# A change to a kernel

A Trainium2 kernel in Tile for eight cores. Each change is traced through the code before it is run; then its result is given, and at the end why.

## The kernel

This version passes the check below. Lines that stand in the diff are not repeated here, as marked.

~~~python
import concourse.bass as bass
import concourse.tile as tile
from concourse import mybir
from concourse.libnrt import (
    PhysicalAddress,
    get_dma_mask_from_physical,
    logical_to_physical_core_id,
)
F32 = mybir.dt.float32
BF = mybir.dt.bfloat16
I32 = mybir.dt.int32
U32 = mybir.dt.uint32
ALU = mybir.AluOpType
ACT = mybir.ActivationFunctionType
ENG = mybir.EngineType
EPS = 1e-5
def input_shard_spec():
    b = ("core_a", "core_b")
    spec = {"L0_attn_x": (b, None, None), "L0_c": (b, None)}
    for n in ("wq", "wk", "wv", "wg"):
        spec["L0_attn_" + n] = (None, "hbm")
    for n in ("bq", "bk", "bv", "bg", "gn_w", "gn_b", "gamma"):
        spec["L0_attn_" + n] = ("hbm",)
    return spec
def kernel(tc, ins, outs):
    nc = tc.nc
    A = {k.replace("L0_", "").replace("attn_", "").replace("ffn_", "f_"): v[:] for k, v in ins.items()}
    out = outs[0][:]
    pid = nc.partition_id()
    hh = pid % 2
    with (
        tc.sbuf_pool(name="cst", bufs=1) as cst,
        tc.sbuf_pool(name="wts", bufs=1) as wts,
# ... lines 34 to 222 stand in the diff
                    else:
# ... lines 224 to 233 stand in the diff
                    for i in range(4):
# ... lines 235 to 242 stand in the diff
                        nc.tensor.matmul(pr[:, cs], sb_[:, c - 1, :], qd[:, cs], start=True, stop=False)
# ... lines 244 to 276 stand in the diff
                pst = pp.tile([128, 2], F32, name="pst", tag="pp")
                nc.tensor.matmul(pst[:], bda[:], mv2[:], start=True, stop=True)
                gm = act.tile([128, 2], F32, name="gm")
                nc.vector.tensor_copy(gm[:], pst[:])
                ab = act.tile([128, 3], F32, name="ab")
# ... lines 282 to 287 stand in the diff
                nc.scalar.activation(rn[:, 0:256], pr[:, 0:256], ACT.Identity, bias=ab[:, 1:2], scale=ab[:, 0:1])
# ... lines 289 to 294 stand in the diff
                    pa = PhysicalAddress.from_phys(pp_, node_id=arm.node_id_4)
                    mask = get_dma_mask_from_physical(arm.pa.phys, pp_)
# ... lines 297 to 307 stand in the diff
                tc.manual_schedule(engines={ENG.PE}),
            ):
                st3 = act.tile([128, 2, 6], F32, name="st3")
                mv3 = act.tile([128, 2, 2], F32, name="mv3")
                rs3 = act.tile([128, 2], F32, name="rs3")
                xn2 = act.tile([128, 2, 256], BF, name="xn2")
                h2T = act.tile([128, 2, 256], BF, name="h2T")
                pt2 = pq2.tile([128, 2, 256], BF, name="pt2")
                for t in range(2):
                    nc.vector.bn_stats(st3[:, t, :], x1[:, t, :])
                    nc.vector.bn_aggr(mv3[:, t, :], st3[:, t, :])
                    nc.vector.tensor_scalar(rs3[:, t:t + 1], mv3[:, t, 1:2], EPS, None, ALU.add)
                    nc.gpsimd.tensor_tensor(rs3[:, t:t + 1], rs3[:, t:t + 1], mhalf[:, 0:1], ALU.pow)
                    nc.vector.tensor_scalar(xn2[:, t, :], x1[:, t, :], mv3[:, t, 0:1], rs3[:, t:t + 1], ALU.subtract, ALU.mult)
                    for k in range(2):
                        nc.tensor.transpose(pt2[:, k, t * 128:(t + 1) * 128], xn2[:, t, k * 128:(k + 1) * 128], ident[:])
                for k in range(2):
                    nc.scalar.activation(h2T[:, k, :], pt2[:, k, :], ACT.Identity, bias=modc[:, 4 + k:5 + k], scale=modc[:, 6 + k:7 + k])
                pl = pq2.tile([128, 2, 8], F32, name="pl")
                for t in range(2):
                    for k in range(2):
                        nc.tensor.matmul(pl[:, t, :], h2T[:, k, t * 128:(t + 1) * 128], gk[:, k, :], start=(k == 0), stop=(k == 1))
                lg = act.tile([128, 2, 8], F32, name="lg")
                nc.vector.tensor_copy(lg[:], pl[:])
                m8 = act.tile([128, 2, 8], F32, name="m8")
                i8 = act.tile([128, 2, 8], U32, name="i8")
                for t in range(2):
                    nc.vector.max(m8[:, t, :], lg[:, t, :])
                    nc.vector.max_index(i8[:, t, :], m8[:, t, :], lg[:, t, :])
                i8f = act.tile([128, 2, 2], F32, name="i8f")
                nc.vector.tensor_copy(i8f[:], i8[:, :, 0:2])
                dm = act.tile([128, 2], F32, name="dm")
                nc.vector.tensor_tensor(dm[:], m8[:, :, 0], m8[:, :, 1], ALU.subtract)
                th = act.tile([128, 2], F32, name="th")
                nc.scalar.activation(th[:], dm[:], ACT.Tanh, scale=0.5)
                w12 = act.tile([128, 2, 2], F32, name="w12")
                nc.vector.tensor_scalar(w12[:, :, 0], th[:], 0.5, 0.5, ALU.mult, ALU.add)
                nc.vector.tensor_scalar(w12[:, :, 1], th[:], -0.5, 0.5, ALU.mult, ALU.add)
                eq = act.tile([128, 2, 2, 8], F32, name="eq")
                for t in range(2):
                    nc.vector.tensor_tensor(eq[:, t], it8[:].unsqueeze(1).to_broadcast([128, 2, 8]),
                                            i8f[:, t, :].unsqueeze(2).to_broadcast([128, 2, 8]), ALU.is_equal)
                    nc.vector.tensor_tensor(eq[:, t], eq[:, t], w12[:, t, :].unsqueeze(2).to_broadcast([128, 2, 8]), ALU.mult)
                comb = act.tile([128, 2, 8], F32, name="comb")
                nc.vector.tensor_tensor(comb[:], eq[:, :, 0, :], eq[:, :, 1, :], ALU.add)
                acc = act.tile([128, 2, 256], F32, name="acc")
                for e in range(8):
                    inter = rot.tile([128, 4, 256], BF, name="inter")
                    for g in range(2):
                        p0 = pq1.tile([128, 2, 256], F32, name="p0")
                        p1 = pq1.tile([128, 2, 256], F32, name="p1")
                        for w, p in ((w0, p0), (w1, p1)):
                            for j in range(2):
                                m = (2 * g + j) * 128
                                for k in range(2):
                                    nc.tensor.matmul(p[:, j, :], w[:, e, k, m:m + 128], h2T[:, k, :], start=(k == 0), stop=(k == 1))
                        s0 = rot.tile([128, 2, 256], BF, name="s0")
                        nc.scalar.activation(s0[:], p0[:], ACT.Silu)
                        nc.vector.tensor_tensor(inter[:, 2 * g:2 * g + 2, :], p1[:], s0[:], ALU.mult)
                    py = pq2.tile([128, 2, 256], F32, name="py")
                    for t in range(2):
                        for m in range(4):
                            nc.tensor.matmul(py[:, t, :], inter[:, m, t * 128:(t + 1) * 128], w2[:, e, m, :], start=(m == 0), stop=(m == 3))
                        if e == 0:
                            nc.vector.tensor_scalar(acc[:, t, :], py[:, t, :], comb[:, t, e:e + 1], None, ALU.mult)
                        else:
                            nc.vector.scalar_tensor_tensor(acc[:, t, :], py[:, t, :], comb[:, t, e:e + 1], acc[:, t, :], ALU.mult, ALU.add)
                for t in range(2):
                    nc.vector.tensor_tensor(acc[:, t, :], acc[:, t, :], gab[:, 256:512], ALU.mult)
                    nc.vector.tensor_tensor(ob[:, t * 256:(t + 1) * 256], acc[:, t, :], x1[:, t, :], ALU.add)
            for arm in tc.SwitchCoreId([ENG.Pool]):
                me = arm.logical % 8
                root = arm.logical - me
                def m_of(r):
                    return get_dma_mask_from_physical(logical_to_physical_core_id(root + r, arm.node_id_4),
                                                      logical_to_physical_core_id(root, arm.node_id_4))
                pa = PhysicalAddress.from_phys(logical_to_physical_core_id(root, arm.node_id_4), node_id=arm.node_id_4)
                cc.remote_dma(F[:, me, :], ob[:], remote_sem=cc.sems[1], pid=pa.pnc, routing_id=pa.rid, dma_engine_mask=m_of(me))
                if me == 0:
                    cc.wait_inc(cc.sems[1], sum(bin(m_of(r)).count("1") for r in range(8)), acquire=[F[:]])
        ov = out.rearrange("b s d -> (b s) d").rearrange("(r t p) d -> p r t d", t=2, p=128)
        for r in range(4):
            (nc.sync if r % 2 else nc.scalar).dma_start(
                ov[:, 2 * r:2 * r + 2], F[:, 2 * r:2 * r + 2, :].rearrange("p r (t d) -> p r t d", t=2))
~~~

## The check

Each version is built for the chip and then run in the instruction-level simulator with its race detector on. The run must end, and the outputs must be finite and agree with the reference within bounds. A version can fail by a data race, a semaphore race, a deadlock, NaN or inf, wrong values, a read of memory that it has not written, or a refusal by the build. The simulator fills memory that was never written with NaN and refuses most reads of bytes that still belong to an earlier tile. Tile gives a tile its slot at its first write; tiles of one tag take their slots in the order in which the code first writes them, while other ready work may be reordered; a deadlock over slots is found when the kernel is built.

## Change 1, to the kernel above

~~~diff
--- before.py
+++ after.py
@@ -34,189 +34,201 @@
         tc.sbuf_pool(name="act", bufs=1) as act,
         tc.sbuf_pool(name="rot", bufs=2) as rot,
     ):
-        xb = act.tile([128, 4, 256], BF, name="xb")
-        xv = A["x"][0].rearrange("(t p) d -> p t d", p=128)
-        for h in range(2):
-            nc.sync.dma_start(xb[:, 2 * h:2 * h + 2, :], xv[:, 2 * h:2 * h + 2, :])
-        cT = cst.tile([128, 2], BF, name="cT")
-        nc.scalar.dma_start(cT[:], A["c"].rearrange("o (k p) -> p (o k)", p=128), allow_slow_non_contiguous=True)
-        wmod = wts.tile([128, 2, 1536], BF, name="wmod")
-        wmv = A["wmod"].rearrange("(k p) n -> p k n", p=128)
-        nc.scalar.dma_start(wmod[:, :, 0:512], wmv[:, :, 0:512])
-        wqT = wts.tile([128, 2, 128], BF, name="wqT")
-        wkv = wts.tile([128, 2, 256], BF, name="wkv")
-        wgT = wts.tile([128, 2, 128], BF, name="wgT")
         def wview(n):
             return A[n].rearrange("(k p) n -> p k n", p=128)
-        nc.sync.dma_start(wkv[:, :, 0:128], wview("wk"))
-        nc.sync.dma_start(wqT[:], wview("wq"))
-        nc.sync.dma_start(wkv[:, :, 128:256], wview("wv"))
-        nc.sync.dma_start(wgT[:], wview("wg"))
-        gcol = cst.tile([128, 1], BF, name="gcol")
-        growb = cst.tile([128, 8], BF, name="growb")
-        nc.gpsimd.dma_start(growb[:], A["gamma"].partition_broadcast(128))
-        gsrc = A["gamma"]
-        nc.gpsimd.dma_start(gcol[:], bass.AP(gsrc.tensor, gsrc.offset, [[1, 8], [0, 16], [1, 1]]),
-                            allow_slow_non_contiguous=True)
-        cols = cst.tile([128, 5], BF, name="cols")
-        for i, n in enumerate(("bq", "bk", "bg", "gn_w", "gn_b")):
-            nc.gpsimd.dma_start(cols[:, i:i + 1], A[n].rearrange("(p o) -> p o", o=1), allow_slow_non_contiguous=True)
-        brow = cst.tile([128, 256], BF, name="brow")
-        nc.vector.memset(brow[:], 0.0)
-        nc.gpsimd.dma_start(brow[0:1, 0:128], A["bk"].rearrange("(o n) -> o n", o=1))
-        nc.gpsimd.dma_start(brow[0:1, 128:256], A["bv"].rearrange("(o n) -> o n", o=1))
-        nc.sync.dma_start(wmod[:, :, 512:1536], wmv[:, :, 512:1536])
-        wo = wts.tile([128, 2, 256], BF, name="wo")
-        nc.sync.dma_start(wo[:, 0, :], A["wo"][bass.ds(hh * 128, 128), :])
-        nc.sync.dma_start(wo[:, 1, :], A["wo"][bass.ds(128 - hh * 128, 128), :])
-        xo = act.tile([128, 2, 256], BF, name="xo")
-        nc.sync.dma_start(xo[:], A["x"][0, bass.ds(hh * 256, 256), :].rearrange("(t p) d -> p t d", p=128))
-        bob = cst.tile([128, 256], BF, name="bob")
-        nc.gpsimd.dma_start(bob[:], A["bo"].partition_broadcast(128))
-        gk = wts.tile([128, 2, 8], BF, name="gk")
-        nc.gpsimd.dma_start(gk[:], A["f_gate_kernel"].rearrange("(k p) n -> p k n", p=128))
-        w0 = wts.tile([128, 8, 2, 512], BF, name="w0")
-        w1 = wts.tile([128, 8, 2, 512], BF, name="w1")
-        w2 = wts.tile([128, 8, 4, 256], BF, name="w2")
-        for e in range(8):
-            nc.sync.dma_start(w0[:, e], A["f_w0_kernel"][e].rearrange("(k p) n -> p k n", p=128))
-            nc.sync.dma_start(w1[:, e], A["f_w1_kernel"][e].rearrange("(k p) n -> p k n", p=128))
-            nc.sync.dma_start(w2[:, e], A["f_wo_kernel"][e].rearrange("(k p) n -> p k n", p=128))
-        ident = cst.tile([128, 128], BF, name="ident")
-        nc.vector.memset(ident[:], 1.0)
-        nc.gpsimd.affine_select(out=ident[:], in_=ident[:], pattern=[[1, 128]], compare_op=ALU.is_equal,
-                                fill=0.0, base=0, channel_multiplier=-1)
-        ones = cst.tile([128, 128], BF, name="ones")
-        nc.vector.memset(ones[:], 1.0)
-        bd = cst.tile([128, 128], BF, name="bd")
-        bda = cst.tile([128, 128], F32, name="bda")
-        for t, v in ((bd, 1.0), (bda, -1.0 / 16.0)):
-            tv = t[:].rearrange("p (a b) -> p a b", b=16)
-            nc.vector.memset(t[:], v)
-            nc.gpsimd.affine_select(out=tv, in_=tv, pattern=[[-16, 8], [0, 16]], compare_op=ALU.is_ge,
-                                    fill=0.0, base=0, channel_multiplier=1)
-            nc.gpsimd.affine_select(out=tv, in_=tv, pattern=[[16, 8], [0, 16]], compare_op=ALU.is_ge,
-                                    fill=0.0, base=15, channel_multiplier=-1)
-        mpar = cst.tile([128, 2], F32, name="mpar")
-        ipar = cst.tile([128, 2], I32, name="ipar")
-        nc.gpsimd.iota(ipar[:], pattern=[[0, 2]], base=0, channel_multiplier=1)
-        nc.vector.tensor_scalar(ipar[:], ipar[:], 4, 1, ALU.logical_shift_right, ALU.bitwise_and)
-        nc.vector.tensor_copy(mpar[:, 1:2], ipar[:, 0:1])
-        nc.vector.tensor_scalar(mpar[:, 0:1], mpar[:, 1:2], -1.0, 1.0, ALU.mult, ALU.add)
-        mhalf = cst.tile([128, 2], F32, name="mhalf")
-        nc.vector.memset(mhalf[:], -0.5)
-        it8 = cst.tile([128, 8], F32, name="it8")
-        nc.gpsimd.iota(it8[:], pattern=[[1, 8]], base=0, channel_multiplier=0, allow_small_or_imprecise_dtypes=True)
-        colf = cst.tile([128, 5], F32, name="colf")
-        nc.vector.tensor_copy(colf[:], cols[:])
-        gcf = cst.tile([128, 1], F32, name="gcf")
-        nc.vector.tensor_copy(gcf[:], gcol[:])
-        grf = cst.tile([128, 8], F32, name="grf")
-        nc.vector.tensor_copy(grf[:], growb[:])
-        D = cst.tile([128, 8, 128], BF, name="D")
-        gsc = cst.tile([128, 8, 128], F32, name="gsc")
-        nc.vector.tensor_copy(gsc[:], grf[:].unsqueeze(2).to_broadcast([128, 8, 128]))
-        nc.vector.memset(gsc[:, :, 0:1], 0.0)
-        idr = cst.tile([128, 8, 128], F32, name="idr")
-        nc.vector.memset(idr[:], 1.0)
-        nc.gpsimd.affine_select(out=idr[:], in_=idr[:], pattern=[[0, 8], [1, 128]], compare_op=ALU.is_equal,
-                                fill=0.0, base=0, channel_multiplier=-1)
-        nc.vector.tensor_tensor_scan(D[:].rearrange("p h n -> p (h n)"), gsc[:].rearrange("p h n -> p (h n)"),
-                                     idr[:].rearrange("p h n -> p (h n)"), 0.0, ALU.mult, ALU.add)
-        Dq = cst.tile([128, 128], F32, name="Dq")
-        zr = cst.tile([128, 128], F32, name="zr")
-        nc.vector.memset(zr[:], 0.0)
-        gcb = cst.tile([128, 128], F32, name="gcb")
-        nc.vector.tensor_copy(gcb[:], gcf[:].to_broadcast([128, 128]))
-        nc.vector.tensor_tensor_scan(Dq[:], gcb[:], zr[:], 1.0, ALU.mult, ALU.add)
-        dk8 = D[:, :, 127]
-        g128 = Dq[:, 127:128]
-        bqe = cst.tile([128, 2], F32, name="bqe")
-        nc.vector.tensor_scalar(bqe[:], mpar[:], colf[:, 0:1], None, ALU.mult)
-        vb = act.tile([128, 4, 8 * 128 + 128], BF, name="vb")
-        nc.gpsimd.memset(vb[:], 0.0)
-        F = act.tile([128, 8, 512], BF, name="F")
-        nc.gpsimd.memset(F[:], 0.0)
-        Gr = act.tile([128, 256], BF, name="Gr")
-        G = act.tile([128, 512], BF, name="G")
-        ob = act.tile([128, 512], BF, name="ob")
-        def vdiag(c):
-            base = vb[:, c, :]
-            return base[:, 0:8 * 144].rearrange("p (h x) -> p h x", x=144)[:, :, 0:16]
-        x1 = act.tile([128, 2, 256], F32, name="x1")
+        with tc.manual_schedule():
+            growb = cst.tile([128, 8], BF, name="growb")
+            nc.scalar.dma_start(growb[:], A["gamma"].partition_broadcast(128))
+            cT = cst.tile([128, 2], BF, name="cT")
+            nc.scalar.dma_start(cT[:], A["c"].rearrange("o (k p) -> p (o k)", p=128), allow_slow_non_contiguous=True)
+            wmod = wts.tile([128, 2, 1536], BF, name="wmod")
+            wmv = A["wmod"].rearrange("(k p) n -> p k n", p=128)
+            nc.scalar.dma_start(wmod[:, :, 0:512], wmv[:, :, 0:512])
+            xb = act.tile([128, 4, 256], BF, name="xb")
+            xv = A["x"][0].rearrange("(t p) d -> p t d", p=128)
+            for h in range(2):
+                nc.sync.dma_start(xb[:, 2 * h:2 * h + 2, :], xv[:, 2 * h:2 * h + 2, :])
+            wqT = wts.tile([128, 2, 128], BF, name="wqT")
+            wkv = wts.tile([128, 2, 256], BF, name="wkv")
+            wgT = wts.tile([128, 2, 128], BF, name="wgT")
+            nc.sync.dma_start(wkv[:, :, 0:128], wview("wk"))
+            nc.sync.dma_start(wqT[:], wview("wq"))
+            nc.sync.dma_start(wkv[:, :, 128:256], wview("wv"))
+            nc.sync.dma_start(wgT[:], wview("wg"))
+            brow = cst.tile([128, 256], BF, name="brow")
+            nc.vector.memset(brow[:].bitcast(U32), 0)
+            nc.sync.dma_start(brow[0:1, 0:128], A["bk"].rearrange("(o n) -> o n", o=1))
+            nc.sync.dma_start(brow[0:1, 128:256], A["bv"].rearrange("(o n) -> o n", o=1))
+            nc.sync.dma_start(wmod[:, :, 512:1536], wmv[:, :, 512:1536])
+            wo = wts.tile([128, 2, 256], BF, name="wo")
+            nc.sync.dma_start(wo[:, 0, :], A["wo"][bass.ds(hh * 128, 128), :])
+            nc.sync.dma_start(wo[:, 1, :], A["wo"][bass.ds(128 - hh * 128, 128), :])
+            xo = act.tile([128, 2, 256], BF, name="xo")
+            nc.sync.dma_start(xo[:], A["x"][0, bass.ds(hh * 256, 256), :].rearrange("(t p) d -> p t d", p=128))
+            w0 = wts.tile([128, 8, 2, 512], BF, name="w0")
+            w1 = wts.tile([128, 8, 2, 512], BF, name="w1")
+            w2 = wts.tile([128, 8, 4, 256], BF, name="w2")
+            bob = cst.tile([128, 256], BF, name="bob")
+            gk = wts.tile([128, 2, 8], BF, name="gk")
+            nc.vector.memset(bob[:].bitcast(U32), 0)
+            nc.sync.dma_start(bob[0:1, :], A["bo"].rearrange("(o n) -> o n", o=1))
+            nc.sync.dma_start(gk[:], A["f_gate_kernel"].rearrange("(k p) n -> p k n", p=128))
+            for e in range(8):
+                nc.sync.dma_start(w0[:, e], A["f_w0_kernel"][e].rearrange("(k p) n -> p k n", p=128))
+                nc.sync.dma_start(w1[:, e], A["f_w1_kernel"][e].rearrange("(k p) n -> p k n", p=128))
+                nc.sync.dma_start(w2[:, e], A["f_wo_kernel"][e].rearrange("(k p) n -> p k n", p=128))
+            idr = cst.tile([128, 8, 128], BF, name="idr")
+            nc.vector.memset(idr[:].rearrange("p h n -> p (h n)").bitcast(U32), 0x3F803F80)
+            ident = cst.tile([128, 128], BF, name="ident")
+            nc.vector.memset(ident[:], 1.0)
+            ones = cst.tile([128, 128], BF, name="ones")
+            nc.vector.memset(ones[:], 1.0)
+            nc.gpsimd.affine_select(out=idr[:], in_=idr[:], pattern=[[0, 8], [1, 128]], compare_op=ALU.is_equal,
+                                    fill=0.0, base=0, channel_multiplier=-1)
+            nc.gpsimd.affine_select(out=ident[:], in_=ident[:], pattern=[[1, 128]], compare_op=ALU.is_equal,
+                                    fill=0.0, base=0, channel_multiplier=-1)
+            ipar = cst.tile([128, 2], I32, name="ipar")
+            nc.gpsimd.iota(ipar[:], pattern=[[0, 2]], base=0, channel_multiplier=1)
+            cols = cst.tile([128, 6], BF, name="cols")
+            gsrc = A["gamma"]
+            for i, n in enumerate(("bq", "bk", "bg", "gn_w", "gn_b")):
+                nc.gpsimd.dma_start(cols[:, i:i + 1], A[n].rearrange("(p o) -> p o", o=1), allow_slow_non_contiguous=True)
+                if i == 1:
+                    nc.gpsimd.dma_start(cols[:, 5:6], bass.AP(gsrc.tensor, gsrc.offset, [[1, 8], [0, 16], [1, 1]]),
+                                        allow_slow_non_contiguous=True)
+            mhalf = cst.tile([128, 2], F32, name="mhalf")
+            nc.vector.memset(mhalf[:], -0.5)
+            it8 = cst.tile([128, 8], F32, name="it8")
+            nc.gpsimd.iota(it8[:], pattern=[[1, 8]], base=0, channel_multiplier=0, allow_small_or_imprecise_dtypes=True)
+            bd = cst.tile([128, 128], BF, name="bd")
+            nc.vector.memset(bd[:], 1.0)
+            bda = cst.tile([128, 128], F32, name="bda")
+            nc.vector.memset(bda[:], -1.0 / 16.0)
+            zr = cst.tile([128, 128], F32, name="zr")
+            nc.vector.memset(zr[:], 0.0)
+            vb = act.tile([128, 4, 8 * 128 + 128], BF, name="vb")
+            nc.vector.memset(vb[:, 0, :].bitcast(U32), 0)
+            Gr = act.tile([128, 256], BF, name="Gr")
+            G = act.tile([128, 512], BF, name="G")
+            ob = act.tile([128, 512], BF, name="ob")
+            F = act.tile([128, 8, 512], BF, name="F")
+            x1 = act.tile([128, 2, 256], F32, name="x1")
+            mpar = cst.tile([128, 2], F32, name="mpar")
+            nc.vector.tensor_scalar(ipar[:], ipar[:], 4, 1, ALU.logical_shift_right, ALU.bitwise_and)
+            nc.vector.tensor_copy(mpar[:, 1:2], ipar[:, 0:1])
+            nc.vector.tensor_scalar(mpar[:, 0:1], mpar[:, 1:2], -1.0, 1.0, ALU.mult, ALU.add)
+            D = cst.tile([128, 8, 128], BF, name="D")
+            gsc = cst.tile([128, 8, 128], BF, name="gsc")
+            sc = cst.tile([128, 2], BF, name="sc")
+            nc.scalar.activation(sc[:], cT[:], ACT.Silu)
+            def dscan(hs):
+                nc.vector.tensor_copy(gsc[:, hs, :], growb[:, hs].unsqueeze(2).to_broadcast([128, 4, 128]))
+                nc.vector.memset(gsc[:, hs, 0:1], 0.0)
+                nc.vector.tensor_tensor_scan(D[:, hs].rearrange("p h n -> p (h n)"), gsc[:, hs].rearrange("p h n -> p (h n)"),
+                                             idr[:, hs].rearrange("p h n -> p (h n)"), 0.0, ALU.mult, ALU.add)
+            dscan(slice(0, 4))
+            st = act.tile([128, 4, 6], F32, name="st")
+            mv = act.tile([128, 4, 2], F32, name="mv")
+            rs = act.tile([128, 4], F32, name="rs")
+            xn = act.tile([128, 4, 256], BF, name="xn")
+            for t in range(4):
+                nc.vector.bn_stats(st[:, t, :], xb[:, t, :])
+                nc.vector.bn_aggr(mv[:, t, :], st[:, t, :])
+                if t % 2:
+                    ts = slice(t - 1, t + 1)
+                    nc.vector.tensor_scalar(rs[:, ts], mv[:, ts, 1], EPS, None, ALU.add)
+                    nc.gpsimd.tensor_tensor(rs[:, ts], rs[:, ts], mhalf[:], ALU.pow)
+            nc.gpsimd.memset(F[:].rearrange("p r n -> p (r n)").bitcast(U32), 0)
+            scb = cst.tile([128, 2, 128], BF, name="scb")
+            nc.vector.tensor_copy(scb[:], sc[:].unsqueeze(2).to_broadcast([128, 2, 128]))
+            modc = cst.tile([128, 8], F32, name="modc")
+            def sel(t):
+                tv = t[:].rearrange("p (a b) -> p a b", b=16)
+                nc.gpsimd.affine_select(out=tv, in_=tv, pattern=[[-16, 8], [0, 16]], compare_op=ALU.is_ge,
+                                        fill=0.0, base=0, channel_multiplier=1)
+                nc.gpsimd.affine_select(out=tv, in_=tv, pattern=[[16, 8], [0, 16]], compare_op=ALU.is_ge,
+                                        fill=0.0, base=15, channel_multiplier=-1)
+            def vdiag(c):
+                return vb[:, c, 0:8 * 144].rearrange("p (h x) -> p h x", x=144)[:, :, 0:16]
+            dk8 = D[:, :, 127]
+            Dq = cst.tile([128, 128], F32, name="Dq")
+            g128 = Dq[:, 127:128]
+            colf = cst.tile([128, 6], F32, name="colf")
+            bqe = cst.tile([128, 2], F32, name="bqe")
+            hT = act.tile([128, 2, 512], BF, name="hT")
+            qeo = act.tile([128, 2, 512], BF, name="qeo")
+            qT = act.tile([128, 512], BF, name="qT")
+            qd = act.tile([128, 512], BF, name="qd")
+            kT = act.tile([128, 512], BF, name="kT")
+            gT = act.tile([128, 512], BF, name="gT")
+            kd = act.tile([128, 4, 128], BF, name="kd")
+            sb_ = act.tile([128, 3, 128], BF, name="sb_")
+            st2 = act.tile([128, 4, 6], F32, name="st2")
+            gab = act.tile([128, 512], F32, name="gab")
+            gsg = act.tile([128, 512], F32, name="gsg")
+            wos = wts.tile([128, 2, 256], BF, name="wos")
+            bog = act.tile([128, 256], BF, name="bog")
         with tc.collective(replica_groups=[list(range(8))], shared_outs=[Gr[:], F[:]], sems=2) as cc:
             with (
                 tc.psum_pool(name="ps1", bufs=1) as ps1,
-                tc.psum_pool(name="pp", bufs=2) as pp,
-                tc.manual_schedule(engines={ENG.PE}),
+                tc.psum_pool(name="pp", bufs=3) as pp,
+                tc.manual_schedule(),
             ):
-                sc = cst.tile([128, 2], BF, name="sc")
-                nc.scalar.activation(sc[:], cT[:], ACT.Silu)
-                scb = cst.tile([128, 2, 128], BF, name="scb")
-                nc.vector.tensor_copy(scb[:], sc[:].unsqueeze(2).to_broadcast([128, 2, 128]))
-                st = act.tile([128, 4, 6], F32, name="st")
-                mv = act.tile([128, 4, 2], F32, name="mv")
-                rs = act.tile([128, 4], F32, name="rs")
-                xn = act.tile([128, 4, 256], BF, name="xn")
-                for t in range(4):
-                    nc.vector.bn_stats(st[:, t, :], xb[:, t, :])
-                    nc.vector.bn_aggr(mv[:, t, :], st[:, t, :])
-                    if t % 2:
-                        ts = slice(t - 1, t + 1)
-                        nc.vector.tensor_scalar(rs[:, ts], mv[:, ts, 1], EPS, None, ALU.add)
-                        nc.gpsimd.tensor_tensor(rs[:, ts], rs[:, ts], mhalf[:], ALU.pow)
-                        for u in (t - 1, t):
-                            nc.vector.tensor_scalar(xn[:, u, :], xb[:, u, :], mv[:, u, 0:1], rs[:, u:u + 1], ALU.subtract, ALU.mult)
-                pm = pp.tile([128, 8], F32, name="pm", tag="pp")
-                modc = cst.tile([128, 8], F32, name="modc")
+                psc = ps1.tile([128, 4, 512], F32, name="psc")
+                am = [rot.tile([128, 8, 128], BF, name="am%d" % c, tag="am") for c in range(4)]
+                s3 = [rot.tile([128, 256], BF, name="s3%d" % c, tag="s3") for c in range(4)]
                 def modcols(j0, offs):
+                    pm = pp.tile([128, 4], F32, name="pm%d" % j0, tag="pp")
                     for j, off in enumerate(offs):
                         for k in range(2):
-                            nc.tensor.matmul(pm[:, j0 + j:j0 + j + 1], wmod[:, k, off:off + 128], sc[:, k:k + 1],
+                            nc.tensor.matmul(pm[:, j:j + 1], wmod[:, k, off:off + 128], sc[:, k:k + 1],
                                              start=(k == 0), stop=(k == 1))
+                    nc.vector.tensor_copy(modc[:, j0:j0 + 2], pm[:, 0:2])
+                    nc.vector.tensor_scalar_add(modc[:, j0 + 2:j0 + 4], pm[:, 2:4], 1.0)
+                for i in range(9):
+                    nc.tensor.matmul(psc[:, i % 4, 0:256].rearrange("p (a n) -> p a n", a=2), ones[:],
+                                     ones[:].unsqueeze(1).to_broadcast([128, 2, 128]), start=True, stop=True)
                 modcols(0, (0, 128, 256, 384))
-                nc.vector.tensor_copy(modc[:, 0:2], pm[:, 0:2])
-                nc.vector.tensor_scalar_add(modc[:, 2:4], pm[:, 2:4], 1.0)
-                hT = act.tile([128, 2, 512], BF, name="hT")
-                qeo = act.tile([128, 2, 512], BF, name="qeo")
-                qd = act.tile([128, 512], BF, name="qd")
-                kT = act.tile([128, 512], BF, name="kT")
-                gT = act.tile([128, 512], BF, name="gT")
-                kd = act.tile([128, 4, 128], BF, name="kd")
-                for h in range(2):
-                    hs = slice(h * 256, h * 256 + 256)
-                    pt = pp.tile([128, 2, 256], BF, name="pt", tag="pt")
+                hs_ = [slice(0, 256), slice(256, 512)]
+                def norm(h):
+                    for u in (2 * h, 2 * h + 1):
+                        nc.vector.tensor_scalar(xn[:, u, :], xb[:, u, :], mv[:, u, 0:1], rs[:, u:u + 1], ALU.subtract, ALU.mult)
+                def transp(h):
+                    pt = pp.tile([128, 2, 256], BF, name="pt%d" % h, tag="pp")
                     for t in range(2):
                         for k in range(2):
                             nc.tensor.transpose(pt[:, k, t * 128:(t + 1) * 128], xn[:, 2 * h + t, k * 128:(k + 1) * 128], ident[:])
-                    for k in range(2):
-                        nc.scalar.activation(hT[:, k, hs], pt[:, k, :], ACT.Identity, bias=modc[:, k:k + 1], scale=modc[:, 2 + k:3 + k])
-                    pk = pp.tile([128, 256], F32, name="pk", tag="pp")
-                    for k in range(2):
-                        nc.tensor.matmul(pk[:], wkv[:, k, 0:128], hT[:, k, hs], start=(k == 0), stop=(k == 1))
-                    nc.scalar.activation(kT[:, hs], pk[:], ACT.Identity, bias=colf[:, 1:2])
-                    pq = pp.tile([128, 256], F32, name="pq", tag="pp")
-                    for k in range(2):
-                        nc.tensor.matmul(pq[:], wqT[:, k, :], hT[:, k, hs], start=(k == 0), stop=(k == 1))
+                    nc.scalar.activation(hT[:, 0, hs_[h]], pt[:, 0, :], ACT.Identity, bias=modc[:, 0:1], scale=modc[:, 2:3])
+                    nc.vector.tensor_scalar(hT[:, 1, hs_[h]], pt[:, 1, :], modc[:, 3:4], modc[:, 1:2], ALU.mult, ALU.add)
+                def projk(h):
+                    pk = pp.tile([128, 256], F32, name="pk%d" % h, tag="pp")
+                    for k in range(2):
+                        nc.tensor.matmul(pk[:], wkv[:, k, 0:128], hT[:, k, hs_[h]], start=(k == 0), stop=(k == 1))
+                    nc.vector.tensor_scalar(kT[:, hs_[h]], pk[:], colf[:, 1:2], None, ALU.add)
+                def projq(h):
+                    pq = pp.tile([128, 256], F32, name="pq%d" % h, tag="pp")
+                    for k in range(2):
+                        nc.tensor.matmul(pq[:], wqT[:, k, :], hT[:, k, hs_[h]], start=(k == 0), stop=(k == 1))
                     for par in range(2):
-                        nc.scalar.activation(qeo[:, par, hs], pq[:], ACT.Identity, bias=bqe[:, par:par + 1], scale=mpar[:, par:par + 1])
-                    nc.vector.scalar_tensor_tensor(qd[:, hs].rearrange("p (c n) -> p c n", n=128), pq[:].rearrange("p (c n) -> p c n", n=128),
+                        nc.scalar.activation(qeo[:, par, hs_[h]], pq[:], ACT.Identity, bias=bqe[:, par:par + 1], scale=mpar[:, par:par + 1])
+                    nc.vector.scalar_tensor_tensor(qd[:, hs_[h]].rearrange("p (c n) -> p c n", n=128), pq[:].rearrange("p (c n) -> p c n", n=128),
                                                    colf[:, 0:1], Dq[:].unsqueeze(1).to_broadcast([128, 2, 128]), ALU.add, ALU.mult)
-                    for c in (2 * h, 2 * h + 1):
-                        pkv = pp.tile([128, 256], F32, name="pkv", tag="pp")
-                        for k in range(2):
-                            nc.tensor.matmul(pkv[:], hT[:, k, c * 128:(c + 1) * 128], wkv[:, k, :], start=(k == 0), stop=False)
-                        nc.tensor.matmul(pkv[:], ones[:], brow[:], start=False, stop=True)
-                        nc.scalar.activation(vdiag(c), pkv[:, 128:256].rearrange("p (h x) -> p h x", x=16), ACT.Copy)
+                def projkv(c):
+                    pkv = pp.tile([128, 256], F32, name="pkv%d" % c, tag="pp")
+                    for k in range(2):
+                        nc.tensor.matmul(pkv[:], hT[:, k, c * 128:(c + 1) * 128], wkv[:, k, :], start=(k == 0), stop=False)
+                    nc.tensor.matmul(pkv[:], ones[:], brow[:], start=False, stop=True)
+                    nc.scalar.activation(vdiag(c), pkv[:, 128:256].rearrange("p (h x) -> p h x", x=16), ACT.Copy)
+                    if c < 3:
                         nc.vector.tensor_tensor(kd[:, c, :].rearrange("p (h x) -> p h x", x=16), pkv[:, 0:128].rearrange("p (h x) -> p h x", x=16),
                                                 dk8.unsqueeze(2).to_broadcast([128, 8, 16]), ALU.mult)
-                    pg = pp.tile([128, 256], F32, name="pg", tag="pp")
-                    for k in range(2):
-                        nc.tensor.matmul(pg[:], wgT[:, k, :], hT[:, k, hs], start=(k == 0), stop=(k == 1))
-                    nc.scalar.activation(gT[:, hs], pg[:], ACT.Silu, bias=colf[:, 2:3])
-                sb_ = act.tile([128, 3, 128], BF, name="sb_")
-                for c in range(3):
-                    pu = pp.tile([128, 128], F32, name="pu", tag="pp")
+                def projg(h):
+                    pg = pp.tile([128, 256], F32, name="pg%d" % h, tag="pp")
+                    for k in range(2):
+                        nc.tensor.matmul(pg[:], wgT[:, k, :], hT[:, k, hs_[h]], start=(k == 0), stop=(k == 1))
+                    nc.scalar.activation(gT[:, hs_[h]], pg[:], ACT.Silu, bias=colf[:, 2:3])
+                def state(c):
+                    pu = pp.tile([128, 128], F32, name="pu%d" % c, tag="pp")
                     nc.tensor.matmul(pu[:], kd[:, c, :], vdiag(c), start=True, stop=True)
                     if c == 0:
                         nc.vector.tensor_tensor(sb_[:, 0, :], pu[:], bd[:], ALU.mult)
@@ -224,10 +236,6 @@
                         um = rot.tile([128, 128], F32, name="um")
                         nc.vector.tensor_tensor(um[:], pu[:], bd[:], ALU.mult)
                         nc.vector.scalar_tensor_tensor(sb_[:, c, :], sb_[:, c - 1, :], g128, um[:], ALU.mult, ALU.add)
-                psc = ps1.tile([128, 4, 512], F32, name="psc")
-                pr = pp.tile([128, 512], F32, name="pr", tag="pt")
-                st2 = act.tile([128, 4, 6], F32, name="st2")
-                am = [rot.tile([128, 8, 128], BF, name="am%d" % c, tag="am") for c in range(4)]
                 def scores(c):
                     cs = slice(c * 128, (c + 1) * 128)
                     o = (c % 2) * 256
@@ -235,8 +243,10 @@
                         r = slice(32 * i, 32 * i + 32)
                         nc.tensor.matmul(psc[:, i, o:o + 256].rearrange("p (a n) -> p a n", a=2), kT[r, cs], qeo[r, :, cs], start=True, stop=True,
                                          tile_position=(32 * i, 0))
-                    nc.vector.tensor_tensor(am[c][:].rearrange("p (i a) n -> p i (a n)", a=2), psc[:, :, o:o + 256],
-                                            D[:].rearrange("p (i a) n -> p i (a n)", a=2), ALU.mult)
+                    nc.scalar.activation(s3[c][:], psc[:, 3, o:o + 256], ACT.Copy)
+                    nc.vector.tensor_tensor(am[c][:, 0:6, :].rearrange("p (i a) n -> p i (a n)", a=2), psc[:, 0:3, o:o + 256],
+                                            D[:, 0:6, :].rearrange("p (i a) n -> p i (a n)", a=2), ALU.mult)
+                    nc.gpsimd.tensor_tensor(am[c][:, 6:8, :].rearrange("p a n -> p (a n)"), s3[c][:], D[:, 6:8, :].rearrange("p a n -> p (a n)"), ALU.mult)
                 def retn(c):
                     cs = slice(c * 128, (c + 1) * 128)
                     if c:
@@ -244,33 +254,48 @@
                     for h in range(8):
                         nc.tensor.matmul(pr[:, cs], vb[:, c, h * 128:(h + 1) * 128], am[c][:, h, :], start=(c == 0 and h == 0), stop=(h == 7))
                     nc.vector.bn_stats(st2[:, c, :], pr[:, cs])
+                pr = ps1.tile([128, 512], F32, name="pr")
+                norm(0)
+                transp(0)
+                norm(1)
+                nc.vector.tensor_copy(colf[:], cols[:])
+                nc.vector.tensor_scalar(bqe[:], mpar[:], colf[:, 0:1], None, ALU.mult)
+                projk(0)
+                nc.vector.tensor_tensor_scan(Dq[:], colf[:, 5:6].to_broadcast([128, 128]), zr[:], 1.0, ALU.mult, ALU.add)
+                projq(0)
+                transp(1)
+                dscan(slice(4, 8))
                 scores(0)
+                projkv(0)
+                nc.vector.memset(vb[:, 1, :].bitcast(U32), 0)
+                sel(bd)
+                projkv(1)
+                projk(1)
+                projq(1)
                 scores(1)
+                state(0)
+                nc.gpsimd.memset(vb[:, 2:4, :].rearrange("p c n -> p (c n)").bitcast(U32), 0)
                 retn(0)
+                projkv(2)
+                projkv(3)
                 scores(2)
+                state(1)
                 retn(1)
+                projg(0)
                 scores(3)
-                retn(2)
-                retn(3)
                 pgm = pp.tile([128, 512], F32, name="pgm", tag="pp")
                 for g, off in enumerate((512, 1280)):
                     for k in range(2):
                         nc.tensor.matmul(pgm[:, g * 256:(g + 1) * 256], scb[:, k, :], wmod[:, k, off:off + 256], start=(k == 0), stop=(k == 1))
-                gab = act.tile([128, 512], F32, name="gab")
-                gsg = act.tile([128, 512], F32, name="gsg")
+                nc.scalar.activation(gab[:], pgm[:], ACT.Abs, scale=2.0)
                 nc.vector.tensor_scalar(gsg[:], pgm[:], 0.0, 0.5, ALU.is_ge, ALU.subtract)
-                nc.scalar.activation(gab[:], pgm[:], ACT.Abs, scale=2.0)
-                nc.gpsimd.tensor_scalar(gab[:], gab[:], 0.5, None, ALU.max)
-                nc.gpsimd.tensor_tensor(gab[:], gab[:], gsg[:], ALU.mult)
-                modcols(4, (768, 896, 1024, 1152))
-                nc.vector.tensor_copy(modc[:, 4:6], pm[:, 4:6])
-                nc.vector.tensor_scalar_add(modc[:, 6:8], pm[:, 6:8], 1.0)
-                wos = wts.tile([128, 2, 256], BF, name="wos")
+                nc.vector.scalar_tensor_tensor(gab[:], gab[:], 0.5, gsg[:], ALU.max, ALU.mult)
+                state(2)
+                sel(bda)
                 nc.gpsimd.tensor_tensor(wos[:], wo[:], gab[:, 0:256].unsqueeze(1).to_broadcast([128, 2, 256]), ALU.mult)
-                xres = act.tile([128, 2, 256], F32, name="xres")
-                bog = act.tile([128, 256], F32, name="bog")
-                nc.gpsimd.tensor_tensor(bog[:], bob[:], gab[:, 0:256], ALU.mult)
-                nc.gpsimd.tensor_tensor(xres[:], xo[:], bog[:].unsqueeze(1).to_broadcast([128, 2, 256]), ALU.add)
+                retn(2)
+                projg(1)
+                retn(3)
                 mv2 = act.tile([128, 2], F32, name="mv2")
                 nc.vector.bn_aggr(mv2[:], st2[:])
                 nc.vector.scalar_tensor_tensor(mv2[:, 1:2], mv2[:, 0:1], mv2[:, 0:1], mv2[:, 1:2], ALU.mult, ALU.add)
@@ -282,6 +307,7 @@
                 nc.vector.scalar_tensor_tensor(ab[:, 2:3], gm[:, 0:1], gm[:, 0:1], gm[:, 1:2], ALU.mult, ALU.add)
                 nc.vector.tensor_scalar(ab[:, 2:3], ab[:, 2:3], -1.0, EPS, ALU.mult, ALU.add)
                 nc.gpsimd.tensor_tensor(ab[:, 2:3], ab[:, 2:3], mhalf[:, 0:1], ALU.pow)
+                nc.gpsimd.tensor_tensor(bog[:], bob[:], gab[:, 0:256], ALU.mult)
                 nc.vector.tensor_tensor(ab[:, 0:1], ab[:, 2:3], colf[:, 3:4], ALU.mult)
                 nc.vector.scalar_tensor_tensor(ab[:, 1:2], gm[:, 0:1], ab[:, 0:1], colf[:, 4:5], ALU.mult, ALU.add)
                 rn = act.tile([128, 512], BF, name="rn")
@@ -289,6 +315,7 @@
                 nc.vector.tensor_scalar(rn[:, 256:512], pr[:, 256:512], ab[:, 0:1], ab[:, 1:2], ALU.mult, ALU.add)
                 nc.vector.tensor_tensor(G[:, 256:512], rn[:, 256:512], gT[:, 256:512], ALU.mult)
                 nc.vector.tensor_tensor(G[:, 0:256], rn[:, 0:256], gT[:, 0:256], ALU.mult)
+                modcols(4, (768, 896, 1024, 1152))
                 for arm in tc.SwitchCoreId([ENG.Pool]):
                     peer = arm.logical ^ 1
                     pp_ = logical_to_physical_core_id(peer, arm.node_id_4)
@@ -297,11 +324,12 @@
                     o = (peer % 2) * 256
                     cc.remote_dma(Gr[:], G[:, o:o + 256], remote_sem=cc.sems[0], pid=pa.pnc, routing_id=pa.rid, dma_engine_mask=mask)
                     cc.wait_inc(cc.sems[0], bin(mask).count("1"), acquire=[Gr[:]])
-                pa2 = pp.tile([128, 2, 256], F32, name="pa2", tag="pt")
-                for t in range(2):
-                    nc.tensor.matmul(pa2[:, t, :], G[:, bass.ds(hh * 256 + t * 128, 128)], wos[:, 0, :], start=True, stop=False)
+                pa2 = pp.tile([128, 2, 256], F32, name="pa2", tag="pp")
+                for t in range(2):
+                    nc.tensor.matmul(pa2[:, t, :], ones[:], bog[:], start=True, stop=False)
+                    nc.tensor.matmul(pa2[:, t, :], G[:, bass.ds(hh * 256 + t * 128, 128)], wos[:, 0, :], start=False, stop=False)
                     nc.tensor.matmul(pa2[:, t, :], Gr[:, t * 128:(t + 1) * 128], wos[:, 1, :], start=False, stop=True)
-                    nc.vector.tensor_tensor(x1[:, t, :], pa2[:, t, :], xres[:, t, :], ALU.add)
+                    nc.vector.tensor_tensor(x1[:, t, :], pa2[:, t, :], xo[:, t, :], ALU.add)
             with (
                 tc.psum_pool(name="pq1", bufs=2) as pq1,
                 tc.psum_pool(name="pq2", bufs=1) as pq2,
~~~

### Trace

1. The diff, hunk by hunk.
 - Hunk 1, setup: it goes under `tc.manual_schedule()`. `growb`, `bob`, `gk`, `brow` move off the gpsimd queue; `bob` becomes one row over zeros; `cols` grows to six columns; `gsc` and `idr` turn bf16; memsets go through uint32.
 - Hunk 1, collective: `pp` has bufs=3, tag `pt` is gone, `manual_schedule()` covers every engine, and the projections become functions.
 - Hunks 2 to 4: `um`, `psc` and `am` lose their old places; `scores` is split over three engines with `s3`; `pr` moves to `ps1`; a new call order follows.
 - Hunks 5 to 7: `bog` on gpsimd, `modcols(4, ...)` later, and the bias in `pa2` by matmul with `xo` as residual.

2. PSUM space. `psc` [128,4,512] fp32 is 8 KiB, or 4 banks. `pr` [128,512] fp32 is 1 bank. `pp` holds its largest tile, `pgm` at 2 KiB, three times: 3 banks. 4+1+3 = 8, the bank count the Trainium skill gives for PSUM. `pst` and `pa2` use tag `pp`, and no tile names tag `pt` any more.

3. Could the three `pp` slots lock with every engine in program order? First writes run pm0, pt0, pk0, pq0, pt1, pkv0, pkv1, pk1, pq1, pu0, pkv2, pkv3, pu1, pg0, pgm, pu2, pg1, pst, pm4, pa2. pq0 takes the slot of pm0, whose readers are the two `modc` writes inside `modcols(0)`. pkv3 (12th) takes that of pq1 (9th), read inside `projq(1)`. pa2 (20th) takes that of pg1 (17th), read by its Silu. Each tile's readers stand in the code before the write that reuses its slot, so every wait points backwards and no cycle forms.

4. The `am` and `s3` slots, two each. am2 needs am0 released: `retn(0)` precedes `scores(2)`. am3 needs am1: `retn(1)` precedes `scores(3)`. Can gpsimd write am2 while PE still reads am0? Its input `s3[2]` comes from ACT's read of `psc`, which follows `scores(2)` on PE, issued after `retn(0)`; matmuls start and complete in program order. s3[2] waits for gpsimd's read of s3[0], already earlier. Closed.

5. Bank sharing in `scores`. ACT reads `psc[:, 3, ...]`, VectorE reads `psc[:, 0:3, ...]`: different banks. GpSimd reads only `s3` and `D`, both SBUF, so it never touches PSUM. In `transp`, ACT and VectorE read two halves of one bank, and `pgm`, `pq` and `pkv` also have two readers; these are ordinary tracked accesses to one tile, on which same-bank pairs of two engines are serialised. The nine warm-up matmuls write finite values in `psc[:, i % 4, 0:256]`; `scores(0)` overwrites them with `start=True` on the same queue.

6. Order of definitions in the main block.
 - `colf` is copied before `bqe`, before `projk(0)` and before the `Dq` scan; `Dq` stands before `projq(0)`.
 - `dscan(slice(0, 4))` runs in setup, `dscan(slice(4, 8))` before `scores(0)` and before `projkv(0)`, which reads `dk8` over all eight heads.
 - `vb[:, 0]` is zeroed in setup, `vb[:, 1]` before `projkv(1)`, `vb[:, 2:4]` before `projkv(2)`.
 - `sel(bd)` precedes `state(0)`; `sel(bda)` precedes `pst`.
 - `retn(1)`, `retn(2)`, `retn(3)` follow `state(0)`, `state(1)`, `state(2)`.
 - `scores(2)` needs columns 256:384 of `kT` and `qeo`: `projk(1)` and `projq(1)` precede it. kd[3] is never written, and `state` stops at c=2.

7. Is 0x3F803F80 safe as a memset value if the immediate passes through fp32? Shifted right by 7 it is 0x7F007F, 23 bits, and the low 7 bits are zero, so fp32 holds it exactly. Both halves are bf16 1.0. `affine_select` then leaves ones where n = p.

8. The decay scans. For each head `gsc[:, hs, 0:1]` is 0, so the state restarts at idr[p,h,0]; splitting the scan into heads 0-3 and 4-7 loses nothing, since head 4 restarts too. gamma comes from bf16 `growb`, so a bf16 `gsc` drops no bits. `Dq` starts at 1.0 and multiplies by `colf[:, 5:6]`, giving g^1 to g^128; column 5 is filled by the sixth DMA, at i == 1.

9. Bias by matmul. `bob` is zeroed on all partitions, then row 0 gets bo. `bog` = bob × gab keeps rows 1-127 at zero, so `ones` against `bog` gives row 0 on all 128 partitions. In `pa2`, t=0 opens with start, runs three matmuls and stops before t=1 opens. t=1's start clears bits of the bank, not data, so t=0's finished sum stays. `x1` adds `xo`: the same total as `xres` before.

10. The accumulation in `pr`: c=0 starts at h=0; c≥1 starts with the `sb_` matmul, `start=True`. Only one group is open at a time. `modcols` does likewise, column by column; `modcols(4)` maps pm 0:2 to modc 4:6 and pm 2:4 plus 1 to 6:8.

11. Queue changes. The Trainium skill ties a casting DMA to GpSimd, so do gamma, bk, bv, bo and the gate kernel, now on SP or ACT, cast? The destinations are bf16. x, c and the other weight matrices already went to bf16 tiles over SP or ACT, and the old code took the vectors as bf16 and only then copied `cols`, `gcol` and `growb` to fp32 in `colf`, `gcf` and `grf`, pointless for an fp32 source. The declared dtype is not printed; the evidence points to bf16. `qT` is allocated and never written or read.

12. Cross-core part. The `F` memset still precedes the collective. On Pool, `bog` is queued before `remote_dma` and `wait_inc`; nothing the peer needs comes after a Pool wait. Each core sends G before it waits.

13. Weighing. The riskiest new access is gpsimd writing half of a reused `am` slot; the `s3` dependency with `retn(0)` before `scores(2)` closes it. Residual doubt lies in the dtype of the moved DMAs and small rounding from bf16 `s3` and `bog`. A pass is the forecast.

Verdict before the run: it passes the check (chance of passing: 84 in 100).

### Result

The version passed the check.

## Why change 1 passed

A near version failed with a data race:

~~~text
concourse.bass_interp.WorkerRaceCondition: Worker process crashed during simulation: 1 (exit code 1)
Worker 1 raised bass_rust.RaceCondition: Multi-core race on F_205: prior op issued by core 0, current op issued by core 1 (detected on core 0)
WRITE(F_205) without proper synchronization with prior op WRITE(F_205) which is core 0 Pool instruction #30, but this WRITE is only synchronized with core 0 Pool instructions through #28.
Prior Instruction I-1520 :  PL Memset out=[dt.uint32@F_205_set:[[2048, 128], [1, 2048]]] mode=Const constant=0  update:S[Pool_88]++1 layer=timed_kernel
[cut]
~~~

From that version to this one:

~~~diff
--- before.py
+++ after.py
@@ -139,4 +139,5 @@
                     nc.vector.tensor_scalar(rs[:, ts], mv[:, ts, 1], EPS, None, ALU.add)
                     nc.gpsimd.tensor_tensor(rs[:, ts], rs[:, ts], mhalf[:], ALU.pow)
+            nc.gpsimd.memset(F[:].rearrange("p r n -> p (r n)").bitcast(U32), 0)
             scb = cst.tile([128, 2, 128], BF, name="scb")
             nc.vector.tensor_copy(scb[:], sc[:].unsqueeze(2).to_broadcast([128, 2, 128]))
@@ -324,5 +325,4 @@
                     cc.remote_dma(Gr[:], G[:, o:o + 256], remote_sem=cc.sems[0], pid=pa.pnc, routing_id=pa.rid, dma_engine_mask=mask)
                     cc.wait_inc(cc.sems[0], bin(mask).count("1"), acquire=[Gr[:]])
-                nc.gpsimd.memset(F[:].rearrange("p r n -> p (r n)").bitcast(U32), 0)
                 pa2 = pp.tile([128, 2, 256], F32, name="pa2", tag="pp")
                 for t in range(2):
~~~

The place most likely to break is the zeroing of `F`, which is in `shared_outs` and which peers write through `cc.remote_dma(F[:, me, :], ob[:], ...)`. A peer's write into core 0's `F` must be ordered behind core 0's own memset. In this version `nc.gpsimd.memset(F[:]...)` stands in setup, before `with tc.collective(...)`, so it comes ahead of both exchanges on Pool.

The near version had the memset after the `Gr` exchange, just before `pa2`. Its message names the pair: the prior op is I-1520, core 0's Pool Memset on `F_205`, Pool instruction #30; core 1's write was synchronized with core 0's Pool only through #28. What core 1 has seen of core 0 when it sends thus ends before the memset. That its knowledge comes from collective entry or from the `Gr` send is likely; the message does not say which.

The rule, from the message: a remote write needs an order after the owner's earlier write. `wait_inc` executes nothing by default, and a local wait of core 0 on `Gr` tells core 1 nothing of a later memset.

The new `s3`, `am` and `pp` reuse is closed by the order of the calls.

On a chip. No chip run of this version is shown, and a pass in the simulator leaves that open.

The trace in hindsight. The forecast was right. Step 12 decided it: "The `F` memset still precedes the collective" is the fact the near version lacks, though the step does not say why a peer's write needs it. Step 13 names `am` reuse as riskiest; the near run's message points to `F`.

Step 12 supposes a Pool wait that does not exist: without `block_collective=True`, `wait_inc` executes nothing on Pool; later uses of `Gr` wait.

Step 3's listing of first writes agrees with the code; its pairings, such as pa2 with the slot of "pg1 (17th)", assume strict rotation by three, which is a guess.

Step 11 rested on unprinted dtypes; the pass settles that the build accepts these DMAs.

Three details of the trace are wrong without bearing on the result. Step 1 says that `um` loses its old place, but its line is unchanged in the diff. Step 8 calls the gamma DMA into column 5 the sixth; issued at `i == 1` after bq and bk, it is the third of six. Step 13 says that gpsimd writes half of an `am` slot; `am[c][:, 6:8, :]` is a quarter of it.

To carry over. When a memset of a buffer that peers write remotely is moved, check that it stands before the synchronization from which the peers' sends take their order; a local `wait_inc` on another buffer does not give it.
